# A change to a kernel

A Trainium2 kernel in raw Bass. Each change is traced through the code before it is run; then its result is given, and at the end why.

## The inputs

From the reference program:

~~~python
kernel_name = 'mk_decoder_preln_d1_seqx_r8_05e152'
~~~

The reference program's inputs, by name, type and shape:

~~~text
x: float32 [32, 128, 128]
ctx_1024: float32 [32, 128, 128]
L0_attn_w_qkv: float32 [384, 128]
L0_attn_w_out: float32 [128, 128]
L0_xattn_Wq: float32 [128, 128]
L0_xattn_bq: float32 [128]
L0_xattn_Wk: float32 [128, 128]
L0_xattn_bk: float32 [128]
L0_xattn_Wv: float32 [128, 128]
L0_xattn_bv: float32 [128]
L0_xattn_Wo: float32 [128, 128]
L0_xattn_bo: float32 [128]
L0_ffn_gate_w: float32 [128, 8]
L0_ffn_w1: float32 [8, 128, 512]
L0_ffn_w2: float32 [8, 512, 128]
~~~

## The kernel

This version passes the check below. Parts that the changes do not touch are left out, as marked.

~~~python
import math
import numpy as np
import concourse.bass as bass
from concourse import mybir
P = 128
B = 32
HEADS, HD = 16, 8
BLK = 32
NBLK = P // BLK
G = 4
NG = HEADS // G
WIN = 2 * BLK
PAIRS = HEADS // 2
VC = 2 * HD + 2
SELF_WINDOW, CROSS_WINDOW = 32, 16
SCALE = 1.0 / math.sqrt(HD)
EPS = 1e-5
MASKED = -1e30
E, F, TOPK = 8, 512, 2
FC = F // P
TOKENS = B * P
CAP = TOKENS + P
ROW = P + 4
SLOTS = (TOKENS * TOPK + E * (P - 1)) // P
U = 8
BLOCKS = -(-SLOTS // U) * U
C_IDENT = 0
C_COS = C_IDENT + P
C_SIN = C_COS + 2 * P
C_MASKS = C_SIN + 2 * P
C_HEAD = C_MASKS + 2 * WIN
C_GROUP = C_HEAD + G
C_BEFORE = C_GROUP + NG
C_IOTA = C_BEFORE + P
C_ROWNO = C_IOTA + E
C_REGION = C_ROWNO + 1
C_BLOCKNO = C_REGION + E
C_END = C_BLOCKNO + BLOCKS
KEYS_OF = [(0, None), (0, 1), (2, 1), (2, 3)]
BLOCK_ORDER = (0, 2, 1, 3)
# ... lines 41 to 53 left out
        for slot in range(2):
# ... lines 55 to 73 left out
def build(nc, x_in, ctxT_in, consts_in, wself_in, wcross_in, cols_in, rows_in, gate_in, w1_in, w2_in, out, parts=3):
    from contextlib import ExitStack
    F32, BF16, I32, U32 = mybir.dt.float32, mybir.dt.bfloat16, mybir.dt.int32, mybir.dt.uint32
    ALU, ACT, AX = mybir.AluOpType, mybir.ActivationFunctionType, mybir.AxisListType
    ctx = ExitStack()
    with ctx:
        def sb(name, shape, dt=F32):
            return ctx.enter_context(nc.sbuf_tensor(name, shape, dt))
        def pb(name):
            return ctx.enter_context(nc.psum_tensor(name, [P, 512], F32))
        def sem(name):
            return ctx.enter_context(nc.semaphore(name))
        sent = nc.dram_tensor("sent_rows", [(E + 1) * CAP, ROW], F32, kind="Internal").ap()
        results = nc.dram_tensor("expert_results", [TOPK * TOKENS, P], F32, kind="Internal").ap()
# ... lines 88 to 92 left out
        rows = sb("rows", [P, 2 * P])
# ... lines 94 to 101 left out
        mean_var = sb("mean_var", [P, 2, 2])
# ... lines 103 to 105 left out
        rstd = sb("rstd", [P, 2])
# ... lines 107 to 119 left out
        att = sb("att", [P, P])
        attT = sb("attT", [P, P])
        p_scores = [pb("p_scores0"), pb("p_scores1")]
        p_probsT = [pb("p_probsT0"), pb("p_probsT1")]
        p_qk, p_v, p_att, p_misc = pb("p_qk"), pb("p_v"), pb("p_att"), pb("p_misc")
        p_xT, p_attT, p_proj = p_misc[:, 0:P], p_misc[:, P:2 * P], p_misc[:, 2 * P:3 * P]
        row = sb("row", [P, 2, TOPK, ROW])
        xn3 = sb("xn3", [P, 2, P])
        x3T = sb("x3T", [P, P])
        logits = sb("logits", [P, 2, E])
        top = sb("top", [P, 2, 8])
        top_at = sb("top_at", [P, 2, 8], U32)
        top_atf = sb("top_atf", [P, 2, TOPK])
        ratio = sb("ratio", [P, 2, 1])
        ratio1 = sb("ratio1", [P, 2, 1])
        onehot = sb("onehot", [P, 2 * TOPK, E])
        begin = sb("begin", [P, E])
        place = sb("place", [P, 2 * TOPK, E])
        mine = sb("mine", [P, 2 * TOPK, E])
        slot_f = sb("slot_f", [P, 2 * TOPK])
        slot_u = sb("slot_u", [P, 2, TOPK], U32)
        result_no = sb("result_no", [P, 2, TOPK])
        pad_row = sb("pad_row", [P, ROW])
        pad_f = sb("pad_f", [P, E + 1])
        pad_u = sb("pad_u", [P, E + 1], U32)
        count_i = sb("count_i", [P, E], I32)
        nblocks_i = sb("nblocks_i", [P, E], I32)
# ... lines 147 to 152 left out
        p_x3T = p_qk[:, 3 * P:4 * P]
# ... lines 154 to 161 left out
        CH = 4
# ... lines 163 to 168 left out
        s_ctx = [sem(f"ctx_loaded{i}") for i in range(2)]
        s_stats, s_mv, s_ve, s_rstd = sem("stats_made"), sem("mean_var_made"), sem("var_eps_made"), sem("rstd_made")
        s_xn, s_xTraw, s_xT = sem("xn_made"), sem("xT_in_psum"), sem("xT_made")
        s_bo = sem("bo_added")
# ... lines 173 to 177 left out
        s_attraw, s_inv, s_att = sem("att_in_psum"), sem("sums_inverted"), sem("att_made")
        s_aTraw, s_aT, s_proj, s_res = sem("attT_in_psum"), sem("attT_made"), sem("proj_in_psum"), sem("x_updated")
        s_st3, s_xn3, s_x3Traw, s_x3T = sem("stats3_made"), sem("xn3_made"), sem("x3T_in_psum"), sem("x3T_made")
        s_rows, s_gate, s_ratio = sem("rows_filled"), sem("gate_in_psum"), sem("ratio_made")
        s_choose, s_onehot, s_placed = sem("choosing_steps"), sem("onehot_made"), sem("places_in_psum")
        s_place, s_slot, s_begun = sem("placing_steps"), sem("slots_made"), sem("begin_moved")
        s_sent = [sem(f"rows_sent{i}") for i in range(2)]
        s_pads, s_padsent, s_table, s_tab = sem("pads_made"), sem("pads_sent"), sem("table_steps"), sem("table_made")
        s_got = [sem(f"rows_got{i}") for i in range(U)]
        s_back = [sem(f"results_sent{i}") for i in range(U)]
        s_gTraw, s_gT, s_up, s_gelu = sem("gotT_in_psum"), sem("gotT_made"), sem("hidden_in_psum"), sem("hidden_made")
        s_hTraw, s_hT, s_down, s_y = sem("hiddenT_in_psum"), sem("hiddenT_made"), sem("y_in_psum"), sem("y_weighted")
        s_read = [sem(f"results_read{i}") for i in range(2)]
        s_plain = sem("waits_standing_alone")
        s_sum, s_out = sem("results_added"), sem("out_written")
        block = ctx.enter_context(nc.Block())
        def cv(at, n):
            return consts[:, at:at + n]
        def x_of(n):
            return x[:, bass.ts(n, P)]
        ident = cv(C_IDENT, P)
        def key_step(j):
            first, second = KEYS_OF[j]
            at = BLOCK_ORDER.index(first)
            return at, (NBLK if second is None else BLOCK_ORDER.index(second)) - at
        def pair_of_blocks(tile, j):
            at, step = key_step(j)
            n = tile.ndim if hasattr(tile, "ndim") else 2
            if n == 2:
                v = tile.rearrange("p (b k) -> p b k", k=BLK)
                return v[:, at:at + step + 1:step, :]
            v = tile.rearrange("p h (b k) -> p h b k", k=BLK)
            return v[:, :, at:at + step + 1:step, :]
        FIRST = -4
        SPAN = [(2, B), (8, B + 4)]
        def steps(eng, kind, step):
            loop_from, last = SPAN[kind]
            pairs = (B - 4 - loop_from) // 2
            for c in range(FIRST, loop_from):
                step(0, c)
            with eng.Fori(0, pairs) as h:
                step(h, loop_from)
                step(h, loop_from + 1)
            for c in range(loop_from + 2 * pairs, last + 1):
                step(0, c)
        def runs(h, c, lead):
            return not isinstance(h, int) or 0 <= c + lead < B
        def wait(eng, s, value):
            if not isinstance(value, int) or value > 0:
                eng.wait_ge(s, value)
        def plain(eng):
            eng.sem_inc(s_plain, 1)
        @block.sync
        def _(sp):
# ... lines 232 to 237 left out
            sp.dma_start(cols[:, :], cols_in).then_inc(s_w, 16)
            sp.dma_start(rows[:, :], rows_in.partition_broadcast(P)).then_inc(s_w, 16)
            sp.dma_start(gate[:, :], gate_in).then_inc(s_w, 16)
            for b in (4, 11, 18, 25):
# ... lines 242 to 244 left out
            for slot in range(2):
                sp.dma_start(ctxT[:, slot, :], ctxT_in[slot]).then_inc(s_ctx[slot], 16)
            if parts > 1:
              with sp.Fori(1, B // 2) as h:
                for slot in range(2):
                    sp.wait_ge(s_vraw, 2 * h + (B + slot - 1))
                    sp.dma_start(ctxT[:, slot, :], ctxT_in[bass.ds(2 * h + slot, 1)].rearrange("o p t -> (o p) t")).then_inc(s_ctx[slot], 16)
            if parts > 2:
                for slot in range(U):
                    sp.wait_ge(s_back[slot], 16 * BLOCKS // U)
                rv = results.rearrange("(n s) d -> s n d", s=P)
                ov = out.rearrange("b s d -> s b d")
                def read(t):
                    if t >= 2:
                        sp.wait_ge(s_sum, TOPK * (t - 1))
                    for k in range(TOPK):
                        sp.dma_start(back[:, t % 2, k, :, :], rv[:, k * B + t * CH:k * B + (t + 1) * CH, :]).then_inc(s_read[t % 2], 16)
# ... lines 262 to 272 left out
        def attention(kind):
            base = B * kind
            own = kind == 0
            w = wself if own else wcross
            wq, wqr, wk, wkr, wv, wo = (
                [w[:, i * P:(i + 1) * P] for i in range(6)] if own
                else [w[:, 0:P], None, w[:, P:2 * P], None, w[:, 2 * P:3 * P], w[:, 3 * P:4 * P]])
            def pe_step(h, c):
                def at(lead):
                    return 2 * h + (c + lead)
                def count(lead):
                    return 2 * h + (c + lead + base)
                if runs(h, c, 1):
                    n = count(1)
                    wait(nc.tensor, s_probs, n)
                    for half in range(2):
                        nc.tensor.matmul(p_scores[half][:, :], ident_bf[:, :],
                                         masks_bf[:, kind * WIN:(kind + 1) * WIN].unsqueeze(1).to_broadcast([P, HEADS // 2, WIN]),
                                         start=True, stop=False, skip_group_check=True)
# ... lines 292 to 299 left out
                if runs(h, c, -1):
# ... lines 301 to 304 left out
                    if runs(h, c, 2):
                        nc.tensor.wait_ge(s_xT, count(2) + 1)
                    nc.tensor.transpose(p_attT, att[:, :], ident).then_inc(s_aTraw, 1)
                if runs(h, c, 2):
                    n = count(2)
                    nc.tensor.wait_ge(s_xT, n + 1)
                    wait(nc.tensor, s_qk, n)
                    if not own and runs(h, c, -3):
                        nc.tensor.wait_ge(s_x3T, at(-3) + 1)
                    q_tokens = xnT[:, (c + 2) % 2, :].rearrange("p (lo hi k) -> p hi lo k", lo=2, k=BLK)
                    if own:
                        nc.tensor.matmul(p_qk[:, 0:P], wq, q_tokens, start=True, stop=True)
                        nc.tensor.matmul(p_qk[:, P:2 * P], wk, xnT[:, (c + 2) % 2, :], start=True, stop=True)
                        nc.tensor.matmul(p_qk[:, 2 * P:3 * P], wqr, q_tokens, start=True, stop=True)
                        nc.tensor.matmul(p_qk[:, 3 * P:4 * P], wkr, xnT[:, (c + 2) % 2, :], start=True, stop=True).then_inc(s_qkraw, 1)
                    else:
                        slot = (c + 2) % 2
                        nc.tensor.matmul(p_qk[:, 0:P], wq, q_tokens, start=True, stop=True)
                        nc.tensor.wait_ge(s_ctx[slot], 16 * h + 16 * ((c + 2) // 2 + 1))
                        nc.tensor.matmul(p_qk[:, P:2 * P], wk, ctxT[:, slot, :], start=True, stop=True).then_inc(s_qkraw, 1)
                if runs(h, c, -1):
                    n = count(-1)
                    nc.tensor.wait_ge(s_aT, n + 1)
                    nc.tensor.matmul(p_proj, attT[:, :], wo, start=True, stop=True).then_inc(s_proj, 1)
                if not own:
                    route_pe(h, c)
# ... lines 331 to 346 left out
                if runs(h, c, 3):
# ... lines 348 to 350 left out
                    wait(nc.tensor, s_res, count(0) if runs(h, c, -1) else 0)
                    nc.tensor.transpose(p_xT, xn[:, (c + 3) % 2, :], ident).then_inc(s_xTraw, 1)
                if not own and runs(h, c, -2):
                    n = at(-2)
                    nc.tensor.wait_ge(s_xn3, n + 1)
                    wait(nc.tensor, s_x3T, n)
                    if runs(h, c, 2):
                        nc.tensor.wait_ge(s_qk, count(2) + 1)
                    nc.tensor.transpose(p_x3T, xn3[:, c % 2, :], ident).then_inc(s_x3Traw, 1)
                if runs(h, c, 2):
                    n = count(2)
                    wait(nc.tensor, s_v, n)
                    src = xnT[:, (c + 2) % 2, :] if own else ctxT[:, (c + 2) % 2, :]
                    for t, j in enumerate((1, 2, 3)):
                        at0, step = key_step(j)
# ... lines 366 to 370 left out
                if runs(h, c, 0):
# ... lines 372 to 378 left out
                    for m in range(PAIRS):
                        for j in range(NBLK):
                            mm = nc.tensor.matmul(p_att[j * BLK:(j + 1) * BLK, m * VC:(m + 1) * VC],
                                                  probsT[:, m, j * BLK:(j + 1) * BLK], values[:, slot, j, m, :],
                                                  start=True, stop=True)
                    mm.then_inc(s_attraw, 1)
            def act_step(h, c):
                def count(lead):
                    return 2 * h + (c + lead + base)
                if runs(h, c, -1):
                    n = count(-1)
                    nc.scalar.wait_ge(s_aTraw, n + 1)
                    wait(nc.scalar, s_proj, n)
                    nc.scalar.copy(attT[:, :], p_attT).then_inc(s_aT, 1)
                if not own and runs(h, c, 2):
                    n = count(2)
                    nc.scalar.wait_ge(s_qkraw, n + 1)
                    wait(nc.scalar, s_spread, n)
                    nc.scalar.activation(qk[:, 1, :], p_qk[:, P:2 * P], ACT.Identity, bias=cols[:, 1:2])
                    nc.scalar.activation(qk[:, 0, :], p_qk[:, 0:P], ACT.Identity, bias=cols[:, 0:1]).then_inc(s_qk, 1)
                if runs(h, c, 0):
                    n = count(0)
                    nc.scalar.wait_ge(s_pTraw, n + 1)
                    wait(nc.scalar, s_attraw, n)
                    for half in range(2):
                        a = nc.scalar.copy(probsT[:, 4 * half:4 * half + 4, :],
                                           p_probsT[half][:, :].rearrange("p (m q) -> p m q", q=P))
                    a.then_inc(s_pT, 1)
                if runs(h, c, 1):
                    n = count(1)
                    nc.scalar.wait_ge(s_shifted, n + 1)
                    wait(nc.scalar, s_pTraw, n)
                    for half in range(2):
                        a = nc.scalar.activation(probs[:, half * 512:half * 512 + 512], p_scores[half][:, :], ACT.Exp, scale=SCALE)
                    a.then_inc(s_probs, 1)
                if runs(h, c, 3):
                    n = count(3)
                    nc.scalar.wait_ge(s_xTraw, n + 1)
                    wait(nc.scalar, s_vraw, n - 1)
                    nc.scalar.copy(xnT[:, (c + 3) % 2, :].rearrange("p (lo hi k) -> p lo hi k", lo=2, k=BLK),
                                   p_xT.rearrange("p (hi lo k) -> p lo hi k", lo=2, k=BLK)).then_inc(s_xT, 1)
                if not own:
                    fill_rows(h, c)
                    route_act(h, c)
                    ratio_act(h, c)
            def pool_step(h, c):
                def count(lead):
                    return 2 * h + (c + lead + base)
                if runs(h, c, 4) or (not own and runs(h, c, -2)):
                    n = count(4)
                    both = 1 if own else 2
                    nc.gpsimd.wait_ge(s_mv, n + 1)
                    if runs(h, c, 3):
                        wait(nc.gpsimd, s_xn, n)
                    if not own and runs(h, c, -3):
                        nc.gpsimd.wait_ge(s_xn3, 2 * h + (c - 2))
                    nc.gpsimd.tensor_tensor(var_eps[:, 0:both], mean_var[:, 0:both, 1:2].squeeze(2) if both == 1 else mean_var[:, :, 1],
                                            eps[:, 0:1].to_broadcast([P, both]), ALU.add).then_inc(s_ve, 1)
                    nc.gpsimd.wait_ge(s_ve, n + 1)
                    nc.gpsimd.tensor_tensor(rstd[:, 0:both], var_eps[:, 0:both], minus_half[:, 0:1].to_broadcast([P, both]), ALU.pow).then_inc(s_rstd, 1)
                if runs(h, c, 2):
                    n = count(2)
                    nc.gpsimd.wait_ge(s_qk, n + 1)
                    wait(nc.gpsimd, s_scores, n)
                    nc.gpsimd.tensor_tensor(k_heads[:, :, 0:P], qk[:, 1:2, :].to_broadcast([P, G, P]),
                                            cv(C_HEAD, G).unsqueeze(2).to_broadcast([P, G, P]), ALU.mult)
                    nc.gpsimd.tensor_tensor(q_groups[:, :, :], qk[:, 0:1, :].to_broadcast([P, NG, P]),
                                            cv(C_GROUP, NG).unsqueeze(2).to_broadcast([P, NG, P]), ALU.mult).then_inc(s_spread, 1)
                if not own and runs(h, c, 4):
                    nc.gpsimd.wait_ge(s_xn, count(4) + 1)
                    nc.gpsimd.tensor_tensor(x_of(2 * h + (c + 4)), x_of(2 * h + (c + 4)), rows[:, P:2 * P], ALU.add).then_inc(s_bo, 1)
                if not own:
                    route_pool(h, c)
            def dve_step(h, c):
                def at(lead):
                    return 2 * h + (c + lead)
                def count(lead):
                    return 2 * h + (c + lead + base)
                norm_now, norm3_now = runs(h, c, 4), not own and runs(h, c, -2)
                if norm_now or norm3_now:
                    n = count(4)
                    wait(nc.vector, s_rstd, n)
                    if norm_now:
                        plain(nc.vector)
                        nc.vector.bn_stats(stats[:, 0, :], x_of(at(4))).then_inc(s_stats, 1)
                    if norm3_now:
                        nc.vector.wait_ge(s_res, count(-2) + 1)
                        plain(nc.vector)
                        nc.vector.bn_stats(stats[:, 1, :], x_of(at(-2))).then_inc(s_st3, 1)
                    if norm_now:
                        nc.vector.wait_ge(s_stats, n + 1)
                        plain(nc.vector)
                        a = nc.vector.bn_aggr(mean_var[:, 0, :], stats[:, 0, :])
                    if norm3_now:
                        nc.vector.wait_ge(s_st3, at(-2) + 1)
                        plain(nc.vector)
                        a = nc.vector.bn_aggr(mean_var[:, 1, :], stats[:, 1, :])
# ... lines 476 to 484 left out
                if runs(h, c, -1):
                    n = count(-1)
                    nc.vector.wait_ge(s_proj, n + 1)
                    if not own:
                        nc.vector.wait_ge(s_bo, n - base + 1)
                    nc.vector.tensor_tensor(x_of(at(-1)), x_of(at(-1)), p_proj, ALU.add).then_inc(s_res, 1)
                if own and runs(h, c, 2):
                    n = count(2)
                    nc.vector.wait_ge(s_qkraw, n + 1)
                    wait(nc.vector, s_spread, n)
                    if True:
                        pq = p_qk[:, :].rearrange("p (t f k) -> p t f k", t=2, f=2)
                        nc.vector.tensor_tensor(turned_cos[:, :, :], pq[:, 0], cv(C_COS, 2 * P).rearrange("p (f k) -> p f k", f=2), ALU.mult)
                        nc.vector.tensor_tensor(turned_sin[:, :, :], pq[:, 1], cv(C_SIN, 2 * P).rearrange("p (f k) -> p f k", f=2), ALU.mult).then_inc(s_rot, 1)
                        nc.vector.wait_ge(s_rot, n + 1)
                        nc.vector.tensor_tensor(qk[:, :, :], turned_cos[:, :, :], turned_sin[:, :, :], ALU.add).then_inc(s_qk, 1)
                if norm_now or norm3_now:
                    n = count(4)
                    nc.vector.wait_ge(s_rstd, n + 1)
                    nc.vector.wait_ge(s_mv, n + 1)
                    if norm3_now:
                        wait(nc.vector, s_rows, at(-2) - 1)
                        a = nc.vector.tensor_scalar(xn3[:, c % 2, :], x_of(at(-2)), mean_var[:, 1, 0:1], rstd[:, 1:2],
                                                    ALU.subtract, ALU.mult).then_inc(s_xn3, 1)
                    if norm_now:
                        wait(nc.vector, s_xTraw, n - 1)
                        a = nc.vector.tensor_scalar(xn[:, c % 2, :], x_of(at(4)), mean_var[:, 0, 0:1], rstd[:, 0:1],
                                                    ALU.subtract, ALU.mult).then_inc(s_xn, 1)
                if not own:
                    route_dve_bank(h, c)
                if runs(h, c, 0):
                    n = count(0)
                    nc.vector.wait_ge(s_attraw, n + 1)
                    pairs = p_att[:, 0:PAIRS * VC].rearrange("p (m v) -> p m v", v=VC)
                    nc.vector.reciprocal(inv_sum[:, :, :], pairs[:, :, 2 * HD:VC]).then_inc(s_inv, 1)
                    nc.vector.wait_ge(s_inv, n + 1)
                    wait(nc.vector, s_aTraw, n)
                    nc.vector.tensor_tensor(att[:, :].rearrange("p (m t d) -> p m t d", t=2, d=HD),
                                            pairs[:, :, 0:2 * HD].rearrange("p m (t d) -> p m t d", t=2),
                                            inv_sum[:, :, :].unsqueeze(3).to_broadcast([P, PAIRS, 2, HD]), ALU.mult).then_inc(s_att, 1)
                if runs(h, c, 2):
                    n = count(2)
# ... lines 527 to 546 left out
            return pe_step, act_step, pool_step, dve_step
        def n_is_first(n):
            return isinstance(n, int) and n == 0
        CHOOSE_STEPS, PLACE_STEPS = 6, 8
        def choosing(h, c):
            if c % 2 == 0 and runs(h, c, -4):
                return True, h + (c - 4) // 2
            return False, None
        def placing(h, c):
            if c % 2 == 1 and runs(h, c, -5):
                return True, h + (c - 5) // 2
            return False, None
        def route_pe(h, c):
            n = 2 * h + (c - 3)
            if runs(h, c, -3):
                nc.tensor.wait_ge(s_x3T, n + 1)
                if c % 2 == 0:
                    wait(nc.tensor, s_begun, h + (c - 4) // 2)
                else:
                    wait(nc.tensor, s_choose, CHOOSE_STEPS * (h + (c - 5) // 2) + 1)
                t = (c - 3) % 2
                nc.tensor.matmul(p_logits[:, t * E:(t + 1) * E], x3T[:, :], gate[:, :], start=True, stop=True).then_inc(s_gate, 1)
            now, pair = placing(h, c)
            if now:
                nc.tensor.wait_ge(s_onehot, pair + 1)
                for g in range(2 * TOPK):
                    for before in range(g + 1):
                        nc.tensor.matmul(p_place[:, g * E:(g + 1) * E], cv(C_BEFORE, P) if before == g else ones[:, :], onehot[:, before, :],
                                         start=(before == 0), stop=(before == g))
                for g in range(2 * TOPK):
                    mm = nc.tensor.matmul(p_total, ones[:, :], onehot[:, g, :], start=(g == 0), stop=(g == 2 * TOPK - 1))
                mm.then_inc(s_placed, 1)
        def route_bank(eng, h, c):
            now, pair = choosing(h, c)
            if now:
                eng.wait_ge(s_choose, CHOOSE_STEPS * pair + 1)
            now, pair = placing(h, c)
            if now:
                eng.wait_ge(s_begun, pair + 1)
        def route_act(h, c):
            if runs(h, c, -2):
                n = 2 * h + (c - 2)
                nc.scalar.wait_ge(s_x3Traw, n + 1)
                wait(nc.scalar, s_gate, n)
                nc.scalar.copy(x3T[:, :], p_x3T).then_inc(s_x3T, 1)
        def fill_rows(h, c):
            if runs(h, c, -4):
                n = 2 * h + (c - 4)
                t = c % 2
                if not isinstance(h, int) or c - 4 >= 2:
                    nc.scalar.wait_ge(s_sent[t], 32 * h + 32 * ((c - 4) // 2))
                nc.scalar.wait_ge(s_xn3, n + 1)
                nc.scalar.copy(row[:, t, :, 0:P], xn3[:, t:t + 1, :].to_broadcast([P, TOPK, P])).then_inc(s_rows, 1)
        def ratio_act(h, c):
            now, pair = choosing(h, c)
            if now:
                nc.scalar.wait_ge(s_choose, CHOOSE_STEPS * pair + 3)
                wait(nc.scalar, s_place, PLACE_STEPS * pair - PLACE_STEPS + 4)
                for t in range(2):
                    a = nc.scalar.activation(ratio[:, t, :], top[:, t, 0:1], ACT.Exp, bias=top[:, t, 1:2], scale=-1.0)
                a.then_inc(s_ratio, 1)
        def route_pool(h, c):
            if runs(h, c, -5):
                t = (c - 5) % 2
                nc.gpsimd.wait_ge(s_slot, h + (c - 5) // 2 + 1)
                nc.gpsimd.wait_ge(s_rows, 2 * h + (c - 5) + 1)
                plain(nc.gpsimd)
                for k in range(TOPK):
                    nc.gpsimd.indirect_dma_start(out=sent, out_offset=bass.IndirectOffsetOnAxis(ap=slot_u[:, t, k:k + 1], axis=0),
                                                 in_=row[:, t, k, :], in_offset=None).then_inc(s_sent[t], 16)
        def route_dve_bank(h, c):
            V = nc.vector
            now, pair = choosing(h, c)
            if now:
                V.wait_ge(s_gate, 2 * pair + 2)
                V.tensor_copy(logits[:, :, :], p_logits.rearrange("p (t e) -> p t e", t=2)).then_inc(s_choose, 1)
            now, pair = placing(h, c)
            if now:
                V.wait_ge(s_placed, pair + 1)
                wait(V, s_begun, pair)
                V.tensor_tensor(place[:, :, :], begin[:, :].unsqueeze(1).to_broadcast([P, 2 * TOPK, E]),
                                p_place.rearrange("p (g e) -> p g e", e=E), ALU.add).then_inc(s_place, 1)
                V.wait_ge(s_place, PLACE_STEPS * pair + 1)
                V.tensor_tensor(begin[:, :], begin[:, :], p_total, ALU.add).then_inc(s_begun, 1)
        def route_dve(h, c):
            V = nc.vector
            now, pair = choosing(h, c)
            if now:
                def done(op):
                    op.then_inc(s_choose, 1)
                def needs(j):
                    V.wait_ge(s_choose, CHOOSE_STEPS * pair + j)
                needs(1)
                wait(V, s_ratio, pair)
# ... lines 641 to 655 left out
            if now:
                def done(op):
                    op.then_inc(s_place, 1)
                def needs(j):
                    V.wait_ge(s_place, PLACE_STEPS * pair + j)
                V.wait_ge(s_ratio, pair + 1)
                done(V.tensor_scalar(ratio1[:, :, :], ratio[:, :, :], 1.0, None, ALU.add))
                if not isinstance(h, int) or c - 5 >= 2:
                    for t in range(2):
                        V.wait_ge(s_sent[t], 32 * h + 32 * ((c - 5) // 2))
                needs(2)
                done(V.reciprocal(row[:, :, 0, P:P + 1], ratio1[:, :, :]))
                needs(3)
                done(V.tensor_tensor(row[:, :, 1, P:P + 1], row[:, :, 0, P:P + 1], ratio[:, :, :], ALU.mult))
                needs(1)
                V.wait_ge(s_onehot, pair + 1)
                done(V.tensor_tensor(mine[:, :, :], place[:, :, :], onehot[:, :, :], ALU.mult))
                done(V.tensor_copy(row[:, :, :, P + 1:P + 2].squeeze(3), result_no[:, :, :]))
                needs(5)
                done(V.tensor_reduce(slot_f[:, :], mine[:, :, :], AX.X, ALU.add))
                needs(6)
                done(V.tensor_scalar(result_no[:, :, :], result_no[:, :, :], float(2 * P), None, ALU.add))
                needs(8)
                V.tensor_copy(slot_u[:, :, :].rearrange("p t k -> p (t k)"), slot_f[:, :]).then_inc(s_slot, 1)
        def route_table():
            V = nc.vector
            count = [0]
            def chain(op):
                op.then_inc(s_table, 1)
                count[0] += 1
                V.wait_ge(s_table, count[0])
            taken = begin[:, :]
            V.wait_ge(s_begun, B // 2)
            chain(V.tensor_scalar(pad_f[:, 0:E], taken, consts[:, C_ROWNO:C_ROWNO + 1], None, ALU.add))
            chain(V.tensor_scalar(pad_f[:, E:E + 1], consts[:, C_ROWNO:C_ROWNO + 1], float(E * CAP), None, ALU.add))
            V.tensor_copy(pad_u[:, :], pad_f[:, :]).then_inc(s_pads, 1)
            chain(V.tensor_tensor(nblocks[:, :], taken, cv(C_REGION, E), ALU.subtract))
            chain(V.tensor_scalar(count_i[:, :], nblocks[:, :], float(P - 1), None, ALU.add))
            chain(V.tensor_scalar(nblocks_i[:, :], count_i[:, :], 7, None, ALU.arith_shift_right))
            chain(V.tensor_copy(ends[:, 0, :], nblocks_i[:, :]))
            for s_, step in enumerate((1, 2, 4)):
                V.tensor_copy(ends[:, s_ + 1, 0:step], ends[:, s_, 0:step])
                chain(V.tensor_tensor(ends[:, s_ + 1, step:E], ends[:, s_, step:E], ends[:, s_, 0:E - step], ALU.add))
            chain(V.tensor_scalar(skip[:, :], ends[:, 0, :], -float(P), float(CAP), ALU.mult, ALU.add))
            number = cv(C_BLOCKNO, BLOCKS)
            chain(V.tensor_tensor(past[:, :, :], number.unsqueeze(2).to_broadcast([P, BLOCKS, E]),
                                  ends[:, 3:4, :].to_broadcast([P, BLOCKS, E]), ALU.is_ge))
            chain(V.tensor_reduce(block_f[:, 0, :], past[:, :, :], AX.X, ALU.add))
            chain(V.tensor_scalar(block_f[:, 0, :], block_f[:, 0, :], float(E - 1), float(F), ALU.min, ALU.mult))
            chain(V.tensor_tensor(past[:, :, :], past[:, :, :], skip[:, :].unsqueeze(1).to_broadcast([P, BLOCKS, E]), ALU.mult))
            chain(V.tensor_reduce(block_f[:, 1, :], past[:, :, :], AX.X, ALU.add))
            chain(V.scalar_tensor_tensor(out=block_f[:, 1, :], in0=number, scalar=float(P), in1=block_f[:, 1, :], op0=ALU.mult, op1=ALU.add))
            chain(V.tensor_scalar(block_f[:, 1, :], block_f[:, 1, :], float(E * CAP), None, ALU.min))
            V.tensor_copy(block_tab[:, :, :], block_f[:, :, :]).then_inc(s_tab, 1)
        LEAD = 4
        def expert_steps(eng, step):
            loop_from = U + 1
            turns = (BLOCKS - LEAD - loop_from) // U
            cols = {}
            for c in range(-2, loop_from):
                step(0, c, cols)
            with eng.Fori(0, turns) as h:
                cols = {}
                for c in range(loop_from, loop_from + U):
                    step(h, c, cols)
            cols = {}
            for c in range(loop_from + U * turns, BLOCKS + 1):
                step(0, c, cols)
        def block_there(h, c, lead):
            return not isinstance(h, int) or 0 <= c + lead < BLOCKS
        def table_at(which, i):
            return block_tab[0:1, which, bass.ds(i, 1)]
        def expert_pe(h, c, cols):
            n = U * h + c
            def col(lead):
                if c + lead not in cols:
                    cols[c + lead] = nc.tensor.value_load(table_at(0, n + lead), min_val=0, max_val=(E - 1) * F)
                return cols[c + lead]
            if block_there(h, c, 0):
                at = col(0)
                nc.tensor.wait_ge(s_gT, n + 1)
                wait(nc.tensor, s_gelu, n)
                nc.tensor.matmul(p_hidden[:, :], gotT[:, :], w1[:, bass.ds(at, F)], start=True, stop=True).then_inc(s_up, 1)
            if block_there(h, c, 1) and (not isinstance(h, int) or c >= 0) and c != 2 * U:
                col(1)
# ... lines 741 to 747 left out
            if block_there(h, c, 1):
                nc.tensor.wait_ge(s_got[(c + 1) % U], 16 * h + 16 * ((c + 1) // U + 1))
                wait(nc.tensor, s_gT, n + 1)
                nc.tensor.transpose(p_gotT, got[:, (c + 1) % U, 0:P], ident).then_inc(s_gTraw, 1)
            if block_there(h, c, 0):
                nc.tensor.wait_ge(s_gelu, n + 1)
# ... lines 754 to 756 left out
                mm.then_inc(s_hTraw, 1)
        def read_rows(h, c, lead, n):
            slot = (c + lead) % U
            if not isinstance(h, int) or c + lead >= U:
                nc.scalar.wait_ge(s_y, n + lead + 1 - U)
            first = nc.scalar.value_load(table_at(1, n + lead), min_val=0, max_val=E * CAP)
            nc.scalar.dma_start(got[:, slot, :], sent[bass.ds(first, P), :]).then_inc(s_got[slot], 16)
        def expert_act(h, c, _):
            n = U * h + c
# ... lines 766 to 778 left out
        def expert_dve(h, c, _):
            n = U * h + c
            if block_there(h, c, -1):
                slot = (c - 1) % U
                nc.vector.wait_ge(s_down, n)
                if not isinstance(h, int) or c - 1 >= U:
                    nc.vector.wait_ge(s_back[slot], 16 * h + 16 * ((c - 1) // U))
                nc.vector.wait_ge(s_got[slot], 16 * h + 16 * ((c - 1) // U + 1))
                nc.vector.tensor_copy(result_at[:, slot:slot + 1], got[:, slot, P + 1:P + 2])
                nc.vector.tensor_scalar(weighted[:, slot, :], p_y, got[:, slot, P:P + 1], None, ALU.mult).then_inc(s_y, 1)
            if block_there(h, c, 0):
                nc.vector.wait_ge(s_hTraw, n + 1)
                wait(nc.vector, s_down, n)
                nc.vector.tensor_copy(hiddenT[:, :, :], p_hiddenT[:, :].rearrange("p (f t) -> p f t", t=P)).then_inc(s_hT, 1)
        def expert_pool(h, c, _):
            n = U * h + c
            if block_there(h, c, -1):
                slot = (c - 1) % U
                nc.gpsimd.wait_ge(s_y, n)
                plain(nc.gpsimd)
                nc.gpsimd.indirect_dma_start(out=results, out_offset=bass.IndirectOffsetOnAxis(ap=result_at[:, slot:slot + 1], axis=0),
                                             in_=weighted[:, slot, :], in_offset=None,
                                             bounds_check=TOPK * TOKENS - 1, oob_is_err=False).then_inc(s_back[slot], 16)
        kinds = [attention(0), attention(1)]
        @block.tensor
        def _(pe):
            pe.wait_ge(s_w, 16 * 6)
            pe.wait_ge(s_const, 6)
            pe.wait_ge(s_zero, 4)
            for k in range(min(parts, 2)):
                steps(pe, k, kinds[k][0])
            if parts > 2:
                pe.wait_ge(s_slot, B // 2)
                pe.wait_ge(s_moe_w, 32)
                pe.wait_ge(s_tab, 1)
                expert_steps(pe, expert_pe)
        @block.scalar
        def _(act):
            for k in range(min(parts, 2)):
                steps(act, k, kinds[k][1])
            if parts > 2:
                act.wait_ge(s_tab, 1)
                for slot in range(2):
                    act.wait_ge(s_sent[slot], 16 * TOPK * B // 2)
                act.wait_ge(s_padsent, 16 * (E + 1))
                expert_steps(act, expert_act)
        @block.gpsimd
        def _(pool):
            nc.gpsimd.memset(k_heads[:, :, :], 0.0).then_inc(s_zero, 1)
            pool.wait_ge(s_w, 16 * 6)
            pool.wait_ge(s_const, 6)
# ... lines 830 to 839 left out
        def _(dve):
            dve.wait_ge(s_w, 16 * 6)
            nc.vector.tensor_copy(ident_bf[:, :], ident).then_inc(s_const, 1)
            nc.vector.tensor_scalar(minus_ident_bf[:, :], ident, -1.0, None, ALU.mult).then_inc(s_const, 1)
            nc.vector.tensor_copy(masks_bf[:, :], cv(C_MASKS, 2 * WIN)).then_inc(s_const, 1)
            nc.vector.memset(eps[:, :], EPS).then_inc(s_const, 1)
# ... lines 846 to 857 left out
            for t in range(2):
                for k in range(TOPK):
                    nc.vector.tensor_scalar(result_no[:, t, k:k + 1], rowno, float(k * TOKENS + t * P), None, ALU.add).then_inc(s_const, 1)
            dve.wait_ge(s_pads, 1)
            nc.vector.tensor_scalar(pad_row[:, P + 1:P + 2], rowno, float(TOPK * TOKENS), None, ALU.add).then_inc(s_const, 1)
            dve.wait_ge(s_const, 12)
            dve.wait_ge(s_x[0], 16)
# ... lines 865 to 867 left out
            if parts > 2:
                route_table()
                expert_steps(dve, expert_dve)
                for t in range(B // CH):
                    dve.wait_ge(s_read[t % 2], 32 * (t // 2 + 1))
                    for k in range(TOPK):
                        part = x[:, t * CH * P:(t + 1) * CH * P].rearrange("p (b d) -> p b d", d=P)
                        if k:
                            dve.wait_ge(s_sum, TOPK * t + k)
                        nc.vector.tensor_tensor(part, part, back[:, t % 2, k, :, :], ALU.add).then_inc(s_sum, 1)
def laid_out(i):
    f = lambda a: np.asarray(a)
    qkv, wo = f(i["L0_attn_w_qkv"]), f(i["L0_attn_w_out"])
    half = np.arange(P).reshape(HEADS, 2, HD // 2)[:, ::-1].reshape(-1)
# ... lines 882 to 896 left out
def kernel(**inputs):
    import concourse.bacc as _bacc
    from concourse.bass_utils import run_bass_kernel_spmd as _run
    nc = _bacc.Bacc("TRN2", target_bir_lowering=False, num_devices=1)
    arrays = laid_out(inputs)
    args = [nc.dram_tensor(n, a.shape, mybir.dt.from_np(a.dtype), kind="ExternalInput").ap() for n, a in arrays.items()]
    out = nc.dram_tensor("out", (B, P, P), mybir.dt.float32, kind="ExternalOutput").ap()
    build(nc, *args, out)
    r = _run(nc, [arrays], core_ids=[0])
    return r.results[0]["out"]
~~~

## The check

Each version is built for the chip and then run in the instruction-level simulator with its race detector on. The run must end, and the outputs must be finite and agree with the reference within bounds. A version can fail by a data race, a semaphore race, a deadlock, NaN or inf, wrong values, a read of memory that it has not written, or a refusal by the build. The simulator fills memory that was never written with NaN and refuses most reads of bytes that still belong to an earlier tile.

## Change 1, to the kernel above

~~~diff
--- before.py
+++ after.py
@@ -123,8 +123,8 @@
         p_probsT = [pb("p_probsT0"), pb("p_probsT1")]
         p_qk, p_v, p_att, p_misc = pb("p_qk"), pb("p_v"), pb("p_att"), pb("p_misc")
         p_xT, p_attT, p_proj = p_misc[:, 0:P], p_misc[:, P:2 * P], p_misc[:, 2 * P:3 * P]
-        row = sb("row", [P, 2, TOPK, ROW])
-        xn3 = sb("xn3", [P, 2, P])
+        row = sb("row", [P, 4, TOPK, ROW])
+        xn3 = sb("xn3", [P, 4, P])
         x3T = sb("x3T", [P, P])
         logits = sb("logits", [P, 2, E])
         top = sb("top", [P, 2, 8])
@@ -137,7 +137,7 @@
         place = sb("place", [P, 2 * TOPK, E])
         mine = sb("mine", [P, 2 * TOPK, E])
         slot_f = sb("slot_f", [P, 2 * TOPK])
-        slot_u = sb("slot_u", [P, 2, TOPK], U32)
+        slot_u = sb("slot_u", [P, 4, TOPK], U32)
         result_no = sb("result_no", [P, 2, TOPK])
         pad_row = sb("pad_row", [P, ROW])
         pad_f = sb("pad_f", [P, E + 1])
@@ -181,7 +181,7 @@
         s_rows, s_gate, s_ratio = sem("rows_filled"), sem("gate_in_psum"), sem("ratio_made")
         s_choose, s_onehot, s_placed = sem("choosing_steps"), sem("onehot_made"), sem("places_in_psum")
         s_place, s_slot, s_begun = sem("placing_steps"), sem("slots_made"), sem("begin_moved")
-        s_sent = [sem(f"rows_sent{i}") for i in range(2)]
+        s_sent = [sem(f"rows_sent{i}") for i in range(4)]
         s_pads, s_padsent, s_table, s_tab = sem("pads_made"), sem("pads_sent"), sem("table_steps"), sem("table_made")
         s_got = [sem(f"rows_got{i}") for i in range(U)]
         s_back = [sem(f"results_sent{i}") for i in range(U)]
@@ -209,16 +209,17 @@
             v = tile.rearrange("p h (b k) -> p h b k", k=BLK)
             return v[:, :, at:at + step + 1:step, :]
         FIRST = -4
-        SPAN = [(2, B), (8, B + 4)]
+        TURN = 4
+        SPAN = [(2, B), (8, B + 5)]
         def steps(eng, kind, step):
             loop_from, last = SPAN[kind]
-            pairs = (B - 4 - loop_from) // 2
+            turns = (B - 4 - loop_from) // TURN
             for c in range(FIRST, loop_from):
                 step(0, c)
-            with eng.Fori(0, pairs) as h:
-                step(h, loop_from)
-                step(h, loop_from + 1)
-            for c in range(loop_from + 2 * pairs, last + 1):
+            with eng.Fori(0, turns) as h:
+                for c in range(loop_from, loop_from + TURN):
+                    step(h, c)
+            for c in range(loop_from + TURN * turns, last + 1):
                 step(0, c)
         def runs(h, c, lead):
             return not isinstance(h, int) or 0 <= c + lead < B
@@ -279,9 +280,9 @@
                 else [w[:, 0:P], None, w[:, P:2 * P], None, w[:, 2 * P:3 * P], w[:, 3 * P:4 * P]])
             def pe_step(h, c):
                 def at(lead):
-                    return 2 * h + (c + lead)
+                    return TURN * h + (c + lead)
                 def count(lead):
-                    return 2 * h + (c + lead + base)
+                    return TURN * h + (c + lead + base)
                 if runs(h, c, 1):
                     n = count(1)
                     wait(nc.tensor, s_probs, n)
@@ -320,7 +321,7 @@
                     else:
                         slot = (c + 2) % 2
                         nc.tensor.matmul(p_qk[:, 0:P], wq, q_tokens, start=True, stop=True)
-                        nc.tensor.wait_ge(s_ctx[slot], 16 * h + 16 * ((c + 2) // 2 + 1))
+                        nc.tensor.wait_ge(s_ctx[slot], 8 * TURN * h + 16 * ((c + 2) // 2 + 1))
                         nc.tensor.matmul(p_qk[:, P:2 * P], wk, ctxT[:, slot, :], start=True, stop=True).then_inc(s_qkraw, 1)
                 if runs(h, c, -1):
                     n = count(-1)
@@ -356,7 +357,7 @@
                     wait(nc.tensor, s_x3T, n)
                     if runs(h, c, 2):
                         nc.tensor.wait_ge(s_qk, count(2) + 1)
-                    nc.tensor.transpose(p_x3T, xn3[:, c % 2, :], ident).then_inc(s_x3Traw, 1)
+                    nc.tensor.transpose(p_x3T, xn3[:, (c - 2) % 4, :], ident).then_inc(s_x3Traw, 1)
                 if runs(h, c, 2):
                     n = count(2)
                     wait(nc.tensor, s_v, n)
@@ -384,7 +385,7 @@
                     mm.then_inc(s_attraw, 1)
             def act_step(h, c):
                 def count(lead):
-                    return 2 * h + (c + lead + base)
+                    return TURN * h + (c + lead + base)
                 if runs(h, c, -1):
                     n = count(-1)
                     nc.scalar.wait_ge(s_aTraw, n + 1)
@@ -423,7 +424,7 @@
                     ratio_act(h, c)
             def pool_step(h, c):
                 def count(lead):
-                    return 2 * h + (c + lead + base)
+                    return TURN * h + (c + lead + base)
                 if runs(h, c, 4) or (not own and runs(h, c, -2)):
                     n = count(4)
                     both = 1 if own else 2
@@ -431,11 +432,13 @@
                     if runs(h, c, 3):
                         wait(nc.gpsimd, s_xn, n)
                     if not own and runs(h, c, -3):
-                        nc.gpsimd.wait_ge(s_xn3, 2 * h + (c - 2))
+                        nc.gpsimd.wait_ge(s_xn3, TURN * h + (c - 2))
                     nc.gpsimd.tensor_tensor(var_eps[:, 0:both], mean_var[:, 0:both, 1:2].squeeze(2) if both == 1 else mean_var[:, :, 1],
                                             eps[:, 0:1].to_broadcast([P, both]), ALU.add).then_inc(s_ve, 1)
                     nc.gpsimd.wait_ge(s_ve, n + 1)
                     nc.gpsimd.tensor_tensor(rstd[:, 0:both], var_eps[:, 0:both], minus_half[:, 0:1].to_broadcast([P, both]), ALU.pow).then_inc(s_rstd, 1)
+                if not own:
+                    route_pool(h, c)
                 if runs(h, c, 2):
                     n = count(2)
                     nc.gpsimd.wait_ge(s_qk, n + 1)
@@ -446,14 +449,12 @@
                                             cv(C_GROUP, NG).unsqueeze(2).to_broadcast([P, NG, P]), ALU.mult).then_inc(s_spread, 1)
                 if not own and runs(h, c, 4):
                     nc.gpsimd.wait_ge(s_xn, count(4) + 1)
-                    nc.gpsimd.tensor_tensor(x_of(2 * h + (c + 4)), x_of(2 * h + (c + 4)), rows[:, P:2 * P], ALU.add).then_inc(s_bo, 1)
-                if not own:
-                    route_pool(h, c)
+                    nc.gpsimd.tensor_tensor(x_of(TURN * h + (c + 4)), x_of(TURN * h + (c + 4)), rows[:, P:2 * P], ALU.add).then_inc(s_bo, 1)
             def dve_step(h, c):
                 def at(lead):
-                    return 2 * h + (c + lead)
+                    return TURN * h + (c + lead)
                 def count(lead):
-                    return 2 * h + (c + lead + base)
+                    return TURN * h + (c + lead + base)
                 norm_now, norm3_now = runs(h, c, 4), not own and runs(h, c, -2)
                 if norm_now or norm3_now:
                     n = count(4)
@@ -502,14 +503,14 @@
                     n = count(4)
                     nc.vector.wait_ge(s_rstd, n + 1)
                     nc.vector.wait_ge(s_mv, n + 1)
-                    if norm3_now:
-                        wait(nc.vector, s_rows, at(-2) - 1)
-                        a = nc.vector.tensor_scalar(xn3[:, c % 2, :], x_of(at(-2)), mean_var[:, 1, 0:1], rstd[:, 1:2],
-                                                    ALU.subtract, ALU.mult).then_inc(s_xn3, 1)
                     if norm_now:
                         wait(nc.vector, s_xTraw, n - 1)
                         a = nc.vector.tensor_scalar(xn[:, c % 2, :], x_of(at(4)), mean_var[:, 0, 0:1], rstd[:, 0:1],
                                                     ALU.subtract, ALU.mult).then_inc(s_xn, 1)
+                    if norm3_now:
+                        wait(nc.vector, s_rows, at(-2) - 3)
+                        a = nc.vector.tensor_scalar(xn3[:, (c - 2) % 4, :], x_of(at(-2)), mean_var[:, 1, 0:1], rstd[:, 1:2],
+                                                    ALU.subtract, ALU.mult).then_inc(s_xn3, 1)
                 if not own:
                     route_dve_bank(h, c)
                 if runs(h, c, 0):
@@ -550,20 +551,20 @@
         CHOOSE_STEPS, PLACE_STEPS = 6, 8
         def choosing(h, c):
             if c % 2 == 0 and runs(h, c, -4):
-                return True, h + (c - 4) // 2
+                return True, TURN // 2 * h + (c - 4) // 2
             return False, None
         def placing(h, c):
             if c % 2 == 1 and runs(h, c, -5):
-                return True, h + (c - 5) // 2
+                return True, TURN // 2 * h + (c - 5) // 2
             return False, None
         def route_pe(h, c):
-            n = 2 * h + (c - 3)
+            n = TURN * h + (c - 3)
             if runs(h, c, -3):
                 nc.tensor.wait_ge(s_x3T, n + 1)
                 if c % 2 == 0:
-                    wait(nc.tensor, s_begun, h + (c - 4) // 2)
+                    wait(nc.tensor, s_begun, TURN // 2 * h + (c - 4) // 2)
                 else:
-                    wait(nc.tensor, s_choose, CHOOSE_STEPS * (h + (c - 5) // 2) + 1)
+                    wait(nc.tensor, s_choose, CHOOSE_STEPS * (TURN // 2 * h + (c - 5) // 2) + 1)
                 t = (c - 3) % 2
                 nc.tensor.matmul(p_logits[:, t * E:(t + 1) * E], x3T[:, :], gate[:, :], start=True, stop=True).then_inc(s_gate, 1)
             now, pair = placing(h, c)
@@ -585,16 +586,16 @@
                 eng.wait_ge(s_begun, pair + 1)
         def route_act(h, c):
             if runs(h, c, -2):
-                n = 2 * h + (c - 2)
+                n = TURN * h + (c - 2)
                 nc.scalar.wait_ge(s_x3Traw, n + 1)
                 wait(nc.scalar, s_gate, n)
                 nc.scalar.copy(x3T[:, :], p_x3T).then_inc(s_x3T, 1)
         def fill_rows(h, c):
             if runs(h, c, -4):
-                n = 2 * h + (c - 4)
-                t = c % 2
-                if not isinstance(h, int) or c - 4 >= 2:
-                    nc.scalar.wait_ge(s_sent[t], 32 * h + 32 * ((c - 4) // 2))
+                n = TURN * h + (c - 4)
+                t = c % 4
+                if not isinstance(h, int) or c - 4 >= 4:
+                    nc.scalar.wait_ge(s_sent[t], 32 * h + 32 * ((c - 4) // 4))
                 nc.scalar.wait_ge(s_xn3, n + 1)
                 nc.scalar.copy(row[:, t, :, 0:P], xn3[:, t:t + 1, :].to_broadcast([P, TOPK, P])).then_inc(s_rows, 1)
         def ratio_act(h, c):
@@ -606,10 +607,10 @@
                     a = nc.scalar.activation(ratio[:, t, :], top[:, t, 0:1], ACT.Exp, bias=top[:, t, 1:2], scale=-1.0)
                 a.then_inc(s_ratio, 1)
         def route_pool(h, c):
-            if runs(h, c, -5):
-                t = (c - 5) % 2
-                nc.gpsimd.wait_ge(s_slot, h + (c - 5) // 2 + 1)
-                nc.gpsimd.wait_ge(s_rows, 2 * h + (c - 5) + 1)
+            if runs(h, c, -6):
+                t = (c - 6) % 4
+                nc.gpsimd.wait_ge(s_slot, TURN // 2 * h + (c - 6) // 2 + 1)
+                nc.gpsimd.wait_ge(s_rows, TURN * h + (c - 6) + 1)
                 plain(nc.gpsimd)
                 for k in range(TOPK):
                     nc.gpsimd.indirect_dma_start(out=sent, out_offset=bass.IndirectOffsetOnAxis(ap=slot_u[:, t, k:k + 1], axis=0),
@@ -660,23 +661,24 @@
                     V.wait_ge(s_place, PLACE_STEPS * pair + j)
                 V.wait_ge(s_ratio, pair + 1)
                 done(V.tensor_scalar(ratio1[:, :, :], ratio[:, :, :], 1.0, None, ALU.add))
-                if not isinstance(h, int) or c - 5 >= 2:
-                    for t in range(2):
-                        V.wait_ge(s_sent[t], 32 * h + 32 * ((c - 5) // 2))
+                half = slice((c - 5) % 4, (c - 5) % 4 + 2)
+                if not isinstance(h, int) or c - 5 >= 4:
+                    for t in range(half.start, half.stop):
+                        V.wait_ge(s_sent[t], 32 * h + 32 * ((c - 5) // 4))
                 needs(2)
-                done(V.reciprocal(row[:, :, 0, P:P + 1], ratio1[:, :, :]))
+                done(V.reciprocal(row[:, half, 0, P:P + 1], ratio1[:, :, :]))
                 needs(3)
-                done(V.tensor_tensor(row[:, :, 1, P:P + 1], row[:, :, 0, P:P + 1], ratio[:, :, :], ALU.mult))
+                done(V.tensor_tensor(row[:, half, 1, P:P + 1], row[:, half, 0, P:P + 1], ratio[:, :, :], ALU.mult))
                 needs(1)
                 V.wait_ge(s_onehot, pair + 1)
                 done(V.tensor_tensor(mine[:, :, :], place[:, :, :], onehot[:, :, :], ALU.mult))
-                done(V.tensor_copy(row[:, :, :, P + 1:P + 2].squeeze(3), result_no[:, :, :]))
+                done(V.tensor_copy(row[:, half, :, P + 1:P + 2].squeeze(3), result_no[:, :, :]))
                 needs(5)
                 done(V.tensor_reduce(slot_f[:, :], mine[:, :, :], AX.X, ALU.add))
                 needs(6)
                 done(V.tensor_scalar(result_no[:, :, :], result_no[:, :, :], float(2 * P), None, ALU.add))
                 needs(8)
-                V.tensor_copy(slot_u[:, :, :].rearrange("p t k -> p (t k)"), slot_f[:, :]).then_inc(s_slot, 1)
+                V.tensor_copy(slot_u[:, half, :].rearrange("p t k -> p (t k)"), slot_f[:, :]).then_inc(s_slot, 1)
         def route_table():
             V = nc.vector
             count = [0]
@@ -818,8 +820,8 @@
                 steps(act, k, kinds[k][1])
             if parts > 2:
                 act.wait_ge(s_tab, 1)
-                for slot in range(2):
-                    act.wait_ge(s_sent[slot], 16 * TOPK * B // 2)
+                for slot in range(4):
+                    act.wait_ge(s_sent[slot], 16 * TOPK * B // 4)
                 act.wait_ge(s_padsent, 16 * (E + 1))
                 expert_steps(act, expert_act)
         @block.gpsimd
~~~

### Trace

1. The hunks in order.
- `row`, `xn3` and `slot_u` go from 2 to 4 slots.
- `s_sent` goes from 2 to 4 semaphores.
- `TURN = 4`, `SPAN[1]` ends at `B + 5`, and `steps` emits four steps per loop trip.
- `at` and `count` in pe, act, pool and dve scale by `TURN`, as does the `s_ctx` wait.
- The PE transpose reads `xn3[:, (c - 2) % 4]`.
- `pool_step` calls `route_pool` before the spread of `k_heads` and `q_groups`.
- `dve_step` writes `xn` before `xn3`, and the `s_rows` wait becomes `at(-2) - 3`.
- `choosing`, `placing`, `route_pe` and `route_act` are rescaled.
- `fill_rows` uses slot `c % 4`.
- `route_pool` moves to lead -6.
- `route_dve` writes only `half` of `row` and `slot_u`.
- The final `s_sent` waits cover 4 slots at `16 * TOPK * B // 4`.

2. Loop coverage. Kind 0 has turns = (28-2)//4 = 6, so the loop covers 2..25 and the tail 26..32. Kind 1 has turns = (28-8)//4 = 5, so the loop covers 8..27 and the tail 28..37. Inside a loop `runs` always answers True. The extremes are 25+4 = 29 and 27+4 = 31, both below 32; the lowest are 2-1 = 1 for own and 8-6 = 2 for cross. Each step is covered once, and no loop step touches a missing token.

3. Parity and scale. Four steps per trip keep c%2 and c%4 equal to the real step's residues, because 4h vanishes in both. The `s_ctx` wait is 32h + 16*((c+2)//2+1). At h=1, c=8 it is 32+96 = 128; the real step 12 uses token 14, the eighth load of slot 0, which is 8*16 = 128. Pairs are 2h + (c-4)//2: h=4, c=10 gives 11, and the real step 26 has (26-4)/2 = 11. Left-out lines of `pe_step`, `dve_step` and `route_dve` may use h; nothing printed shows a stale factor.

4. Does one slot number mean one token everywhere? `xn3` is written for token c-2 at (c-2)%4, and PE reads the same slot in that step. `fill_rows` handles token c-4 at c%4, equal to (c-4)%4. `placing` handles tokens c-5 and c-4 in slots (c-5)%4 and the next one; c odd gives 0..1 at c=5 and 2..3 at c=7. `route_pool` handles token c-6 at (c-6)%4. At c=9: `xn3` token 7 slot 3, fill token 5 slot 1, gates for tokens 4,5 in slots 0,1, send token 3 slot 3. All agree.

5. Is `row` overwritten while a send reads it? `nc.scalar.wait_ge(s_sent[t], 32 * h + 32 * ((c - 4) // 4))`: token 4 (c=8, h=0) waits for 32, both sends of token 0. Token 23 (c=11, h=4) waits for 128+32 = 160, five earlier tokens in slot 3 (3,7,11,15,19). In the tail, c=35 is token 31 and waits for 32*7 = 224. The prologue skips c<8, where each slot is fresh. Each wait demands the full count for everything issued on that semaphore. The next send needs `s_rows` from the later fill, so it cannot supply part of that count. The Trainium skill warns that partial DMA counts prove nothing and that in-flight transfers sharing a semaphore can mislead; the total count here avoids both.

6. Gate columns and `slot_u`. `placing` at c=9, h=0 handles tokens 4,5 and waits for `s_sent[0]` and `s_sent[1]` at 32; c=11 does slots 2 and 3 at 32. At h=3, c=9 the tokens are 16,17 and the wait is 96+32 = 128, four earlier tokens. Offsets in `slot_u` are protected by the same waits, which come before its copy in program order. ACT's columns 0:P and DVE's P, P+1 are different bytes.

7. Are sends reading complete rows? Token 0 at c=6 waits `s_slot` ≥ 1 and `s_rows` ≥ 1; token 1 at c=7 waits 1 and 2. `slot_u` is copied after `needs(8)`. Counting the increments gives place 1, ratio1 2, reciprocal 3, product 4, mine 5, number copy 6, reduce 7, advance 8. So every gate and number column is done before `s_slot`.

8. `xn3` reuse. Token n waits for `s_rows` ≥ n-3, so token n-4 has been copied by ACT. Does that also cover PE's transpose of token n-4? ACT runs `fill_rows` for n-4 at step n. At step n-1 it already ran `route_act` for token n-3, which waits `s_x3Traw` ≥ n-2. PE's increment sits on the transpose itself, so token n-4's read has finished. Nothing is exposed.

9. Swapped norms in DVE. Pool overwrites `rstd` and `var_eps` after `s_xn` ≥ n and `s_xn3` ≥ TURN*h+(c-2), waiting for both consumers whichever goes last. `mean_var` is rewritten by DVE itself. The following `bn_aggr` stands behind a `s_stats` or `s_st3` wait, so the order of the two reads carries no weight. The earlier `xn` only lets Pool's `x_of` addition begin sooner; it waits `s_xn` ≥ count(4)+1, after both `bn_stats` and the normalisation of that slice.

10. Can the moved `route_pool` block the ring? At even c it waits for the pair placed in step c-1. That placing needs `s_sent` for tokens c-10 and c-9, sent at Pool steps c-4 and c-3. It needs PE's place matmuls of step c-1 and ACT's ratio of step c-2. Pool's spread of step c serves token c+2, whose scores PE takes at step c+1, later than anything awaited. Pool's step c `rstd` precedes `route_pool`, so DVE step c can proceed. ACT's `s_qk` at step c-1 needs spreads only through token c, Pool step c-2. `fill_rows` token c-4 needs token c-8, sent at Pool step c-2. Every edge points to an earlier position.

11. The end. Token 31 is sent at c=37, the new last step. Other engines emit nothing there: c-5 = 32 fails `runs`. Each slot receives 8 tokens times 32 = 256, and the ACT wait is 16*2*32//4 = 256 on all four. PE still waits `s_slot` ≥ 16.

12. Operands. `row[:, half, 0, P:P+1]` is [P,2,1], matching `ratio1`. `row[:, half, :, P+1:P+2].squeeze(3)` is [P,2,2], matching `result_no`. `slot_u[:, half, :]` is contiguous and flattens to 4. Growth is 2112+1024+16 bytes per partition, small.

13. Forecast: it should pass. The riskiest access is ACT and DVE refilling a row slot while its scatter is in flight; the `s_sent[t]` waits with full counts of 32 per token close it. The remaining doubt lies in left-out lines that might index by h.

Verdict before the run: it passes the check (chance of passing: 89 in 100).

### Result

The version passed the check.

## Why change 1 passed

A near version deadlocked:

~~~text
DeadlockException: Deadlock detected!
simulate(): machine quiescent with 8 timeline(s) still parked — deadlock:
  The program has branches, so an instruction said to be still to come may never run.
  Core 0: ACT is stuck at I-5181 (EventSemaphore, just before kernel.py:764): rows_sent0 (Sem148) is 256 and must be >= 512. Everything found on this core that adds to it has run; PL I-6300 (DMACopy, kernel.py:616) is the last in program order.
[cut]
~~~

From that version to this one:

~~~diff
--- before.py
+++ after.py
@@ -821,6 +821,6 @@
             if parts > 2:
                 act.wait_ge(s_tab, 1)
-                for slot in range(2):
-                    act.wait_ge(s_sent[slot], 16 * TOPK * B // 2)
+                for slot in range(4):
+                    act.wait_ge(s_sent[slot], 16 * TOPK * B // 4)
                 act.wait_ge(s_padsent, 16 * (E + 1))
                 expert_steps(act, expert_act)
~~~

The fragile place is the handover from routing to the expert loop. Before `expert_steps`, ACT must know that every scatter into `sent` has landed, because `read_rows` then loads from it.

In this version `route_pool` issues `TOPK` = 2 scatters per token on `s_sent[t]`, `t = (c - 6) % 4`, each adding 16. The 32 tokens split into 8 per semaphore, so each ends at 8 × 32 = 256. The wait asks `16 * TOPK * B // 4` = 256 on all four: reachable, and reached only when all its scatters are complete.

The near version kept `range(2)` and `16 * TOPK * B // 2` = 512. Its message says `rows_sent0` "is 256 and must be >= 512", and that everything found that adds to it has run, so ACT parks for ever. In the earlier passing kernel two semaphores took 16 tokens each, 16 × 32 = 512, so the same lines were right there.

The rule comes from the code's arithmetic and the message: a wait may not exceed the total its semaphore ever receives. The DMA page adds that only the full count shows the data has landed. Waiting for 256 on slots 0 and 1 alone would leave the other two semaphores unwaited there (not run).

The trace in hindsight. The forecast was right. Step 11 decided it: 8 tokens times 32 is 256 per slot, and "16*2*32//4 = 256 on all four"; the near version's 256 against 512 confirms that total. The recount agrees for the loop spans 8..27 and 28..37, the waits 160 and 224 in step 5, the eight placing increments in step 7, and 2112+1024+16 bytes in step 12. Step 10 orders PE's score work and step 3 the scaling partly over left-out lines; the pass shows that neither led to a fault in the simulator, though a stale factor of h that only loosens a wait covered elsewhere could go unseen. The pass does not settle the chip.

To carry over. When work is spread over more semaphores, recompute every wait on them, the final drain after the loop included: both how many semaphores it covers and the total each one receives.
